# Decoder layer: self-attention, cross-attention and top-two mixture-of-experts feed-forward

A Trainium2 kernel in raw Bass, and a series of changes to it. Each change is traced through the code, then its result is given.

The kernel runs self-attention and cross-attention over four batches of 512 rows, routes every row to two of eight experts, and then works through 39 expert slots of 128 rows. For each slot SP loads weights and slot data, Tensor turns the rows and forms the hidden layer, ACT applies Gelu, and Tensor multiplies by the expert's second weights, using high and low parts that ACT and Vector make. Vector computes the routing steps, writes the slot plan in two parts (slots 0 to 16 early, 17 to 38 later) and scales each slot's output. Hidden, weight and output buffers alternate in pairs. Each engine has its own instruction stream, and counting semaphores such as `s_mm1`, `s_h`, `s_hl`, `s_wl`, `s_mm2` and `s_yw` order them.

## The inputs

The reference program's inputs, by name, type and shape:

~~~text
x: float32 [4, 512, 256]
ctx_1024: float32 [4, 64, 256]
L0_attn_w_q: float32 [256, 256]
L0_attn_w_k: float32 [256, 256]
L0_attn_w_v: float32 [256, 256]
L0_attn_w_o: float32 [256, 256]
L0_xattn_wq: float32 [256, 256]
L0_xattn_bq: float32 [256]
L0_xattn_wk: float32 [256, 256]
L0_xattn_bk: float32 [256]
L0_xattn_wv: float32 [256, 256]
L0_xattn_bv: float32 [256]
L0_xattn_wo: float32 [256, 256]
L0_xattn_bo: float32 [256]
L0_ffn_router_w: float32 [8, 256]
L0_ffn_w1: float32 [8, 1024, 256]
L0_ffn_w2: float32 [8, 256, 1024]
~~~

## The kernel

This version passes the check below. Parts that the changes do not touch are left out, as marked.

~~~python
from contextlib import ExitStack
import concourse.bass as bass
from concourse import mybir
F32 = mybir.dt.float32
BF16 = mybir.dt.bfloat16
F32R = mybir.dt.float32r
I32 = mybir.dt.int32
U32 = mybir.dt.uint32
ALU = mybir.AluOpType
ACT = mybir.ActivationFunctionType
AX = mybir.AxisListType
P = 128
NB, S, D = 4, 512, 256
H, HD = 16, 16
SC = 64
T = NB * S
NT = T // P
QT = S // P
KD = D // P
NE, FF = 8, 1024
KF = FF // P
HG = 4
NU = H // HG
VW = 32
SCALE = HD ** -0.5
EPS = 1e-5
Q_PART = (0, 1, 2, 0, 1, 0)
K_PART = (0, 0, 0, 1, 1, 2)
Q_RUNS = ((0, 3), (3, 2), (5, 1))
STACK_LOADS = len(Q_RUNS) + len(K_PART)
ROWS = HD * len(Q_PART)
MROWS = ROWS + 3
M3W = 96
CAP = T // P
NSLOT = (2 * T) // P + NE - 1
PAD_BLOCK = NE * CAP
EARLY = 2 * (NB - 1) * S // P - NE + 1
assert EARLY * P <= 2 * (NB - 1) * S - NE * (P - 1) + P - 1
META_GROUPS = ((0, 1), (1, 4), (4, 8), (8, 12), (12, EARLY), (EARLY, 20), (20, 24), (24, 28), (28, 32), (32, 36), (36, NSLOT))
assert all(hi == lo for (_, hi), (lo, _) in zip(META_GROUPS, META_GROUPS[1:]))
NO_TOKEN = 2 * T
HB = H // 2
NHB = 2 * NB
NUN = NB * NU
KBUF = 4
MT = HG * (S // P)
Q_IN = {1: 4, 3: 5, 5: 6, 7: 7}
K_IN = {2: 4, 4: 5, 6: 6, 8: 7}
V_IN = {3: (2, 0), 4: (2, 1), 5: (3, 0), 6: (3, 1)}
QK_AT, V_AT, TURN_AT, FIRST_TURN_AT = 3, 11, 7, 2
# ... lines 51 to 65 left out
NP = H // 2
MAXW = 3 * H
E_ORDER = tuple((ph, b) for ph in range(2) for b in range(4))
E_AT = {part: n for n, part in enumerate(E_ORDER)}
X_ORDER = ((0, 0), (0, 1), (0, 2), (1, 0), (0, 3), (1, 1), (1, 2), (1, 3))
X_AT = {part: n for n, part in enumerate(X_ORDER)}
NE_TILES = 2 * NT
RING = {use: n for n, use in enumerate(ring_order())}
def decoder_layer(nc, x, xT, ctxT, wqT, wkT, wvT, woT, xwq, xbq, xwk, xbk, xwv, xbv, xwo, xbo,
                  rwT, w1T, w2T, out):
    ctx = ExitStack()
    KB = 1024
    BASE = 16512
    R_CONST = BASE
    R_Q = R_CONST + 11 * KB + 768
    R_K = R_Q + 64 * KB
    R_V = R_K + 64 * KB
    R_O = R_V + 16 * KB
    R_P = R_O + 32 * KB
    R_END = R_P + 20 * KB
    assert R_END <= nc.sbuf_usable_end, (R_END, nc.sbuf_usable_end)
    place = {}
    def sb(name, cols, dt, region, rows=P):
        width = cols * (2 if dt == BF16 else 4)
        at = place.get(region, region)
        place[region] = at + (width + 31) // 32 * 32
        return nc.alloc_sbuf_tensor_at(name, [rows, cols], dt, offset=at)
    def sem(name):
        return ctx.enter_context(nc.semaphore(name))
    def ds(start, n):
        return slice(start, start + n) if isinstance(start, int) else bass.ds(start, n)
    identf = sb("identf", P, F32, R_CONST)
    identb = sb("identb", P, BF16, R_CONST)
# ... lines 99 to 107 left out
    steps1 = sb("steps1", CAP, F32, R_CONST, 1)
    numbers = sb("numbers", NSLOT, F32, R_CONST, 1)
    pad_meta = sb("pad_meta", 2 * (PAD_BLOCK + 1), F32, R_CONST)
    meta = [sb(f"meta{k}", 2 * NT, F32, R_CONST) for k in range(2)]
# ... lines 112 to 130 left out
    ends = sb("ends", NE, F32, R_CONST, 1)
    wide = sb("wide", NSLOT * NE, F32, R_CONST, 1)
    wide2 = sb("wide2", NSLOT * NE, F32, R_CONST, 1)
    planf = [sb(f"planf{i}", NSLOT, F32, R_CONST, 1) for i in range(3)]
    plan = [sb(f"plan{i}", NSLOT, I32, R_CONST, 1) for i in range(2)]
    nmx = [sb(f"nmx{i}", HG * QT, F32, R_CONST) for i in range(2)]
    mres = [sb(f"mres{i}", HG * QT, F32, R_CONST) for i in range(2)]
    m3 = [sb(f"m3_{i}", M3W, BF16, R_CONST) for i in range(2)]
    mT = [sb(f"mT{i}", P, BF16, R_CONST, 3 * HG * QT) for i in range(2)]
    assert place[R_CONST] <= R_Q
    qst = sb("qst", NB * H * S, BF16, R_Q, MROWS)
    kst = sb("kst", KBUF * HB * S, BF16, R_K, MROWS)
    vall = sb("vall", NT * D, F32, R_V)
    W_REG = R_K + 32 * KB
    place[W_REG] = W_REG
    parts = [[sb(f"parts{i}{n}", 3 * S, BF16, W_REG) for n in "qk"] for i in range(2)]
    tmp = [[sb(f"tmp{i}{n}", S, F32, W_REG) for n in "qk"] for i in range(2)]
# ... lines 148 to 151 left out
    wk_p = sb("wk_p", KD * D, F32, W_REG)
    assert place[W_REG] <= R_K + 64 * KB
    place[R_Q] = R_Q + 48 * KB
    xTb = [sb(f"xTb{b}", KD * S, F32, R_Q) for b in range(NB)]
    assert place[R_Q] <= R_K
    oT = sb("oT", NB * NU * S, F32, R_O)
    probs = [sb(f"probs{i}", S, F32, R_P) for i in range(8)]
    vu = [sb(f"vu{i}", QT * HG * VW, F32, R_P) for i in range(2)]
    wn = D * KD
    place[R_V] = R_V
    xr = sb("xr", NT * D, F32, R_V)
    LATE = R_K + 32 * KB
    place[LATE] = LATE
    wo_s = sb("wo_s", wn, F32, LATE)
    xwq_s = sb("xwq_s", wn, F32, LATE)
    xwo_s = sb("xwo_s", wn, F32, LATE)
    bo_s = sb("bo_s", D, F32, LATE)
    rw_s = sb("rw_s", KD * NE, F32, LATE)
    bq_s = sb("bq_s", KD, F32, LATE)
    bk_s = sb("bk_s", KD, F32, LATE)
    bq4_s = sb("bq4_s", KD, F32, LATE)
    kept = place[LATE]
    xwk_s = sb("xwk_s", wn, F32, LATE)
    xwv_s = sb("xwv_s", wn, F32, LATE)
    ctx_s = sb("ctx_s", wn, F32, LATE)
    bv_s = sb("bv_s", D, F32, LATE)
    assert place[LATE] <= R_K + 48 * KB
    place[LATE] = kept
    ybuf2 = [sb(f"ybuf2_{i}", D, F32, LATE) for i in range(QT)]
    xTs2 = sb("xTs2", KD * S, F32, LATE)
    assert place[LATE] <= R_K + 48 * KB
    def at_expert(e, name, cols, dt, rows=P):
        return sb(name, cols, dt, R_Q + 8 * KB * e, rows)
    EW = KF * D
    KW = NB * HB * SC
    place[R_K] = R_K
    for e in range(2, NE):
        place[R_Q + 8 * KB * e] = R_Q + 8 * KB * e
    k2h = [sb(f"k2h{m}", KW, F32R, R_K) for m in range(KD)]
    k2l = [sb("k2l0", KW, F32R, R_K), at_expert(5, "k2l1", KW, F32R)]
    v2bd = at_expert(2, "v2bd", NB * NP * 2 * VW, F32)
    v2all = at_expert(3, "v2all", NB * D, F32)
    q2t = at_expert(3, "q2t", KD * S, F32)
    qh = sb("qh", KD * S, F32R, R_K)
    ql = sb("ql", KD * S, F32R, R_K)
    assert place[R_K] <= LATE
    k2t = at_expert(4, "k2t", KD * NB * SC, F32)
    k2th = at_expert(4, "k2th", KD * NB * SC, F32R)
    k2tl = at_expert(4, "k2tl", KD * NB * SC, F32R)
    place[R_K], place[R_P] = R_K, R_P
    w2h = [sb(f"w2h{i}", EW, F32R, R_K) for i in range(2)]
    w2l = [sb(f"w2l{i}", EW, F32R, R_K) for i in range(2)]
    assert place[R_K] <= LATE
    hidh = [sb(f"hidh{i}", FF, F32R, R_P) for i in range(2)]
    hidl = [sb(f"hidl{i}", FF, F32R, R_P) for i in range(2)]
    assert place[R_P] <= R_END
    place[R_P] = R_P
    probs2 = [sb(f"probs2_{i}", S, F32, R_P) for i in range(NP)]
    nmx2 = sb("nmx2", H * QT, F32, R_P)
    mres2 = sb("mres2", H * QT, F32, R_P)
    m32 = sb("m32", QT * MAXW, BF16, R_P)
    mT2 = sb("mT2", S, BF16, R_P, MAXW)
    assert place[R_P] <= R_END
    Y_REG = R_K + 48 * KB
    osb = [sb(f"osb{i}", D, F32, Y_REG) for i in range(2)]
    o2 = [sb(f"o2_{i}", D, F32, Y_REG) for i in range(2)]
    ybuf = [[sb(f"ybuf{i}", D, F32, Y_REG) for i in range(QT)], ybuf2]
    xTs = [sb("xTs", KD * S, F32, Y_REG), xTs2]
    pick = sb("pick", NP * P, BF16, Y_REG, MAXW)
    mine = sb("mine", HB, F32, Y_REG)
    rec = [sb(f"rec{i}", H, F32, Y_REG) for i in range(2)]
    bst = [[sb(f"bst{ph}_{i}", 6, F32, Y_REG) for i in range(QT)] for ph in range(2)]
    mv = [sb(f"mv{ph}", 2 * QT, F32, Y_REG) for ph in range(2)]
    ve = [sb(f"ve{ph}", QT, F32, Y_REG) for ph in range(2)]
    nm = [sb(f"nm{ph}", QT, F32, Y_REG) for ph in range(2)]
    rstd = [sb(f"rstd{ph}", QT, F32, Y_REG) for ph in range(2)]
    nmr = [sb(f"nmr{ph}", QT, F32, Y_REG) for ph in range(2)]
    assert place[Y_REG] <= R_K + 64 * KB
    place[R_Q] = R_Q
    wexp = sb("wexp", NE * EW, F32, R_Q)
    place[R_O] = R_O
    w1c = [sb(f"w1c{i}", KD * FF, F32, R_O) for i in range(2)]
    hidT = [sb(f"hidT{i}", FF, F32, R_O) for i in range(2)]
    xt = [sb(f"xt{i}", D, F32, R_O) for i in range(2)]
    xtT = [sb(f"xtT{i}", D, F32, R_O) for i in range(2)]
    yw = [sb(f"yw{i}", D, F32, R_O) for i in range(2)]
    mt = sb("mt", 2 * NSLOT, F32, R_O)
    fst = [sb(f"fst{i}", 6, F32, R_O) for i in range(NT)]
    fmv = sb("fmv", 2 * NT, F32, R_O)
    fve = sb("fve", NT, F32, R_O)
    fnm = sb("fnm", NT, F32, R_O)
    frs = sb("frs", NT, F32, R_O)
    fmr = sb("fmr", NT, F32, R_O)
    assert place[R_O] <= R_P
    ps = ctx.enter_context(nc.psum_tensor("ps", [P, 8, 512], F32))
    scr = [nc.dram_tensor(f"scr{n}", [NHB, 3, P, S], BF16).ap() for n in "qk"]
    x2d = nc.dram_tensor("x2d", [T, D], F32).ap()
    acc = nc.dram_tensor("acc", [T, D], F32).ap()
    metas = nc.dram_tensor("metas", [(PAD_BLOCK + 1) * P, 2], F32).ap()
# ... lines 251 to 301 left out
    s_slot = sem("slots_ready")
    s_disp = [sem(f"metas_scattered_{i}") for i in range(2)]
    s_cnt = sem("count_matmul_ready")
    s_plan = sem("plan_step")
    s_planned = sem("plan_ready")
    s_we = sem("expert_weights_loaded")
    s_mt = [sem(f"meta_loaded_{n}") for n in range(len(META_GROUPS))]
    s_g = [sem(f"x_gathered_{n}") for n in range(2)]
    s_tpx = sem("tile_x_turned")
    s_xtT = sem("tile_x_copied")
    s_mm1 = sem("hidden_ready")
    s_h = sem("gelu_ready")
    s_hh = sem("gelu_high_ready")
    s_hl = sem("gelu_low_ready")
    s_wh = sem("w2_high_ready")
    s_wl = sem("w2_low_ready")
    s_w1c = [sem(f"w1_loaded_{k}") for k in range(2)]
    s_mm2 = sem("expert_out_ready")
    s_yw = sem("weighted_out_ready")
    s_sc = sem("outputs_added")
    s_fin = [sem(f"sums_loaded_{b}") for b in range(NB)]
    s_fs = sem("final_stats")
    s_fa = sem("final_mean_var")
    s_fm = sem("final_shift_ready")
    s_fv = sem("final_var_eps")
    s_xt0 = sem("gather_buffers_cleared")
    s_fr = sem("final_rstd_ready")
    s_fn = sem("final_normed")
# ... lines 330 to 351 left out
    def bank(n, k=1):
        return ps[:, n:n + k, :].rearrange("p a b -> p (a b)")
    FILLED = 21
    LG_STEP, SEL_STEP, POS_STEP, RT = 2, 17, 18, 21
    def slot_meta(t, c):
        return mt[:, 2 * t + c:2 * t + c + 1]
    block = ctx.enter_context(nc.Block())
    def ready(*use):
        return RING[use] + 1
    def ring_bank(*use):
        return RING[use] % 4
    def q_cols(w, h):
        return (w * HG + h) * S
    def k_cols(w, h):
        return (w * HG + h) % (KBUF * HB) * S
    def tiles_of(ph, b):
        return QT * E_AT[ph, b]
    def rows_of(ph, b):
        return QT * X_AT[ph, b]
    def router_bank(b):
        return 1 if b < NB - 1 else 7
    def ring2(i):
        return 6 - i % 2
    def third_part(engine, hb, qk):
        part = parts[hb % 2][qk]
        engine.tensor_tensor(part[:, 2 * S:3 * S], tmp[hb % 2][qk][:, :], part[:, S:2 * S],
                             ALU.subtract).then_inc(s_p3[hb % 2], 1)
    @block.sync
    def _(sp):
        def load_x(b):
            sp.dma_start(xTb[b][:, :].rearrange("p (k n) -> p k n", k=KD),
                         xT.rearrange("(k p) n -> p k n", p=P)[:, :, b * S:(b + 1) * S]).then_inc(s_xT[b], 16)
        def load_w(i, w_s, w):
            sp.dma_start(w_s[:, :].rearrange("p (k n) -> p k n", k=KD), w.rearrange("(k p) n -> p k n", p=P)).then_inc(s_w[i], 16)
# ... lines 386 to 393 left out
        def store_parts(hb):
            for qk in range(2):
                sp.wait_ge(s_p3[hb % 2], hb // 2 * 2 + qk + 1)
                sp.dma_start(scr[qk][hb].rearrange("r p t -> p r t"),
                             parts[hb % 2][qk][:, :].rearrange("p (r t) -> p r t", r=3)).then_inc(s_st[hb % 2][qk], 16)
# ... lines 399 to 417 left out
        def max_rows(w):
            sp.wait_ge(s_mfree, ready("turn", w))
            for r in range(3):
                sp.dma_start(qst[ROWS + r:ROWS + r + 1, q_cols(w, 0):q_cols(w + 1, 0)].rearrange("p (a t) -> p a t", t=P),
                             mT[w % 2][HG * QT * r:HG * QT * (r + 1), :]).then_inc(s_mrow[w % 2], 16)
# ... lines 423 to 443 left out
        def load_residual(b):
            sp.wait_ge(s_vu, 2 + NU * (b + 1))
            sl = slice(QT * b, QT * (b + 1))
            sp.dma_start(xr[:, :].rearrange("p (n d) -> p n d", d=D)[:, sl, :],
                         x.rearrange("(n p) d -> p n d", p=P)[:, sl, :]).then_inc(s_xr[b], 16)
# ... lines 449 to 462 left out
        def load_expert(e):
            sp.dma_start(wexp[:, ds(e * EW, KF * D)].rearrange("p (k n) -> p k n", k=KF),
                         w2T[ds(e, 1)].rearrange("e (k p) n -> p (e k) n", p=P)).then_inc(s_we, 16)
        x_v = xr[:, :].rearrange("p (n d) -> p n d", d=D)
        def store_x2(b):
            sp.wait_ge(s_xn, rows_of(1, b) + QT)
            for k, dst in enumerate((x2d, acc)):
                sp.dma_start(dst.rearrange("(n p) d -> p n d", p=P)[:, QT * b:QT * (b + 1), :],
                             x_v[:, QT * b:QT * (b + 1), :]).then_inc((s_x2, s_x2l)[b == NB - 1][k], 16)
# ... lines 472 to 483 left out
        def load_w1(t, j):
# ... lines 485 to 487 left out
            sp.dma_start(w1c[j % 2][:, :].rearrange("p (k f) -> p k f", k=KD),
                         w1T[ds(e, 1)].rearrange("e (k p) f -> p (e k) f", p=P)).then_inc(s_w1c[j % 2], 16)
        sp.wait_ge(s_on, NE_TILES)
        sp.wait_ge(s_planned, 1)
        sp.wait_ge(s_disp[0], 16 * 2 * QT * 2)
        sp.wait_ge(s_disp[1], 16 * 2 * QT)
        def load_meta(t, group):
            row = sp.value_load(plan[1][0:1, ds(t, 1)], min_val=0, max_val=PAD_BLOCK * P)
            sp.dma_start(mt[:, 2 * t:2 * t + 2], metas[ds(row, P), :]).then_inc(s_mt[group], 16)
        def load_metas(group):
            for t in range(*META_GROUPS[group]):
                load_meta(t, group)
# ... lines 500 to 505 left out
        for t in range(2, NSLOT):
            load_w1(t, t)
            for group, (lo, hi) in enumerate(META_GROUPS):
                if lo == EARLY and t == EARLY - 5:
                    sp.wait_ge(s_planned, 2)
                    sp.wait_ge(s_disp[1], 16 * 2 * QT * 2)
                if group > 2 and lo - 5 == t:
                    load_metas(group)
        sp.wait_ge(s_sc, 16 * NSLOT)
        acc_v, out_v = (a.rearrange("(n p) d -> p n d", p=P) for a in (acc, out))
        xr_v = xr[:, :].rearrange("p (n d) -> p n d", d=D)
# ... lines 517 to 523 left out
    def _(pool):
# ... lines 525 to 538 left out
        pool.wait_ge(s_m3, 2)
        def copy(to, of, start=0):
            v = one[start:start + of.shape[0], :]
            for _ in of.shape[2:]:
                v = v.unsqueeze(1)
            return pool.tensor_tensor(to, of, v.to_broadcast(list(of.shape)), ALU.mult)
# ... lines 545 to 547 left out
        def split_rest(hb, qk):
            pool.wait_ge(s_p2, 2 * hb + qk + 1)
            third_part(pool, hb, qk)
# ... lines 551 to 564 left out
        def max_parts(w):
# ... lines 566 to 570 left out
            pool.wait_ge(s_msplit, 3 * w + 1)
            pool.tensor_tensor(rs[:, :], mx[:, :], out3[:, 0, :], ALU.subtract).then_inc(s_msplit, 1)
            pool.wait_ge(s_msplit, 3 * w + 2)
            copy(out3[:, 1, :], rs[:, :]).then_inc(s_msplit, 1)
            pool.wait_ge(s_msplit, 3 * w + 3)
            pool.tensor_tensor(out3[:, 2, :], rs[:, :], out3[:, 1, :], ALU.subtract).then_inc(s_m3, 1)
        for hb in range(1, 4):
            for qk in range(2):
# ... lines 579 to 590 left out
        def fill(ins):
            filled[0] += 1
            ins.then_inc(s_fill, 1)
# ... lines 594 to 634 left out
        def k2_blocks(out, part, m):
            pool.tensor_tensor(out[:, :].rearrange("p (b h k) -> p b h k", h=HB, k=SC),
                               part[:, m * NB * SC:(m + 1) * NB * SC].rearrange("p (b k) -> p b k", k=SC).unsqueeze(2)
                               .to_broadcast([P, NB, HB, SC]),
                               mine[:, :].unsqueeze(1).unsqueeze(3).to_broadcast([P, NB, HB, SC]), ALU.mult).then_inc(s_k2l, 1)
# ... lines 640 to 647 left out
        def add_bias(b):
            pool.wait_ge(s_tp3, 2 * X_AT[0, b] + 2)
            v = xr[:, b * QT * D:(b + 1) * QT * D].rearrange("p (t n) -> p t n", t=QT)
            pool.tensor_tensor(v, v, bo_s[:, :].unsqueeze(1).to_broadcast([P, QT, D]), ALU.add).then_inc(s_xb, 1)
# ... lines 652 to 674 left out
        def known(t):
            return (NB - 1) * S if t < EARLY else T
        def checked(t):
            pool.reg_add(last_row, nothing, known(t) - 1)
            return dict(bounds_check=last_row, oob_is_err=False)
# ... lines 680 to 719 left out
    def _(act):
# ... lines 721 to 726 left out
        def part2(hb, qk):
            act.wait_ge(s_mfree, ready("qk"[qk], hb))
            act.activation(parts[hb % 2][qk][:, S:2 * S], tmp[hb % 2][qk][:, :], ACT.Copy).then_inc(s_p2, 1)
        def copy_o2(ph, b, t):
            n = tiles_of(ph, b) + t
            act.wait_ge(s_tp2, n + 1)
            act.activation(o2[n % 2][:, :], ps[:, 2, 0:D], ACT.Copy).then_inc(s_o2, 1)
        FIRST_O2 = {9: 0, 11: 1, 13: 2, 15: 3}
        def exps(u):
# ... lines 736 to 757 left out
        def copy_xT(ph, b, pair):
# ... lines 759 to 763 left out
            act.activation(xTs[ph][:, :].rearrange("p (k t) -> p k t", k=KD)[:, :, 2 * P * pair:2 * P * (pair + 1)],
                           ps[:, 4, :].rearrange("p (k t) -> p k t", k=KD), ACT.Copy).then_inc(s_xTs, 1)
        def normalise(ph, b):
            act.wait_ge(s_rstd, E_AT[ph, b] + 1)
# ... lines 768 to 771 left out
        def q2_out(b, m):
            act.wait_ge(s_q2, KD * b + m + 1)
            act.wait_ge(s_ql, b)
            act.activation(q2t[:, m * S:(m + 1) * S], ps[:, ring2(m), :], ACT.Identity, bias=bq4_s[:, m:m + 1],
                           scale=SCALE).then_inc(s_q2t, 1)
        def q2_high(b):
            act.wait_ge(s_q2t, KD * (b + 1))
            act.activation(qh[:, :], q2t[:, :], ACT.Copy).then_inc(s_qh, 1)
        def exp2(b, p):
            act.wait_ge(s_e2, NP * b + p + 1)
            if b > 0:
                act.wait_ge(s_pv2, NU * (b - 1) + p // 2 + 1)
            act.activation(probs2[p][:, :], ps[:, ring2(p), :], ACT.Exp).then_inc(s_exp2, 1)
        def o2_out(b, g):
            act.wait_ge(s_pv2, NU * b + g + 1)
            act.activation(oT[:, (NU * b + g) * S:(NU * b + g + 1) * S], ps[:, 7, :], ACT.Copy).then_inc(s_oev2, 1)
        def router_exp(b):
            act.wait_ge(s_rt, RT * b + LG_STEP)
            act.activation(pr[:, :], lg[:, :], ACT.Exp).then_inc(s_rx, 1)
# ... lines 791 to 871 left out
        normalise(1, 3)
        def copy_xtT(t, j):
            act.wait_ge(s_tpx, t + 1)
            act.activation(xtT[j % 2][:, :], ps[:, 6, 0:D], ACT.Copy).then_inc(s_xtT, 1)
        copy_xtT(0, 0)
        copy_xT(1, 3, 0)
        copy_xT(1, 3, 1)
        copy_xtT(1, 1)
        router_exp(3)
        act.activation(ahead[:, 2:3], ahead[:, 1:2], ACT.Gelu)
        def gelu(t, j):
            act.wait_ge(s_mm1, t + 1)
            if not (isinstance(t, int) and t < 2):
                act.wait_ge(s_hl, t - 1)
            act.activation(hidT[j % 2][:, :], bank(2 * (j % 2), 2), ACT.Gelu).then_inc(s_h, 1)
        def gelu_high(t, j):
            act.wait_ge(s_h, t + 1)
            if not (isinstance(t, int) and t < 2):
                act.wait_ge(s_mm2, t - 1)
            act.activation(hidh[j % 2][:, :], hidT[j % 2][:, :], ACT.Copy).then_inc(s_hh, 1)
        def w2_high(t, j):
            e = act.value_load(plan[0][0:1, ds(t, 1)], min_val=0, max_val=NE - 1)
            if not (isinstance(t, int) and t < 2):
                act.wait_ge(s_mm2, t - 1)
            act.activation(w2h[j % 2][:, :], wexp[:, ds(e * EW, EW)], ACT.Copy).then_inc(s_wh, 1)
        act.wait_ge(s_planned, 1)
        act.wait_ge(s_we, 16 * NE)
        w2_high(0, 0)
        gelu(0, 0)
        gelu_high(0, 0)
        w2_high(1, 1)
        def slot_front(t, j):
            last = isinstance(t, int)
            if not (last and t + 1 >= NSLOT):
                gelu(t + 1, j + 1)
            if not (last and t + 2 >= NSLOT):
                copy_xtT(t + 2, j + 2)
            if not (last and t + 1 >= NSLOT):
                gelu_high(t + 1, j + 1)
            if not (last and t + 2 >= NSLOT):
                w2_high(t + 2, j + 2)
        for t in range(4):
            slot_front(t, t)
        with act.Fori(1, EARLY // 4 - 1) as i:
            for j in range(4):
                slot_front(4 * i + j, j)
        act.wait_ge(s_planned, 2)
        with act.Fori(EARLY // 4 - 1, NSLOT // 4) as i:
            for j in range(4):
                slot_front(4 * i + j, j)
        for t in range(NSLOT // 4 * 4, NSLOT):
            slot_front(t, t)
        for n in range(NT - QT):
            act.wait_ge(s_fm, n // QT + 1)
            act.activation(xr[:, n * D:(n + 1) * D], xr[:, n * D:(n + 1) * D], ACT.Identity, bias=fmr[:, n:n + 1],
                           scale=frs[:, n:n + 1]).then_inc(s_fn, 1)
    @block.vector
    def _(dve):
        def rest_of_part1(hb, qk):
            dve.wait_ge(s_p1, 2 * hb + qk + 1)
            if hb >= 2:
                dve.wait_ge(s_p3[hb % 2], hb // 2 * 2)
            dve.scalar_tensor_tensor(
                out=tmp[hb % 2][qk][:, :], in0=ps[:, ring_bank("qk"[qk], hb), :],
                scalar=SCALE if qk == 0 else 1.0, in1=parts[hb % 2][qk][:, 0:S],
                op0=ALU.mult, op1=ALU.subtract).then_inc(s_mfree, 1)
        def v_out(b, i):
            dve.wait_ge(s_mready, ready("v", b, i))
            dve.tensor_copy(vall[:, (b * QT + 2 * i) * D:(b * QT + 2 * i + 2) * D],
                            ps[:, ring_bank("v", b, i), :]).then_inc(s_mfree, 1)
# ... lines 942 to 991 left out
        def context_k():
# ... lines 993 to 998 left out
            dve.wait_ge(s_k2p, 1)
            dve.tensor_tensor(k2tl[:, :], k2t[:, :], k2th[:, :], ALU.subtract).then_inc(s_k2p, 1)
        def k2_high_blocks(m):
            dve.wait_ge(s_fill, FILLED)
# ... lines 1003 to 1055 left out
        def q2_low(b):
            dve.wait_ge(s_qh, b + 1)
            dve.tensor_tensor(ql[:, :], q2t[:, :], qh[:, :], ALU.subtract).then_inc(s_ql, 1)
        def row_max2(b, i):
            t, m = i // KD, i % KD
            dve.wait_ge(s_m2r, NP * b + i + 1)
            dve.tensor_reduce(nmx2[:, t * H + m * HB:t * H + (m + 1) * HB], ps[:, ring2(i), :].rearrange("p (h k) -> p h k", k=SC),
                              AX.X, ALU.max, negate=True).then_inc(s_m2f, 1)
        def max2_parts(b):
# ... lines 1065 to 1068 left out
            dve.wait_ge(s_m2s, 3 * b + 1)
            dve.tensor_tensor(mres2[:, :], nmx2[:, :], out3[:, :, 0], ALU.subtract).then_inc(s_m2s, 1)
            dve.wait_ge(s_m2s, 3 * b + 2)
            dve.tensor_copy(out3[:, :, 1], mres2[:, :]).then_inc(s_m2s, 1)
            dve.wait_ge(s_m2s, 3 * b + 3)
            dve.tensor_tensor(out3[:, :, 2], mres2[:, :], out3[:, :, 1], ALU.subtract).then_inc(s_m2p, 1)
        def max2_T(b):
            dve.wait_ge(s_m2t, b + 1)
            dve.wait_ge(s_exp2, NP * b)
            dve.tensor_copy(mT2[:, :], ps[:, 7, :].bitcast(BF16)[0:MAXW, 0:S]).then_inc(s_m2c, 1)
        def v3(t):
            return t[:, :].rearrange("p (t e) -> p t e", e=NE)
        def over_experts(v):
            return v.unsqueeze(2).to_broadcast([P, QT, NE])
        def over_tiles(v):
            return v.unsqueeze(1).to_broadcast([P, QT, NE])
        def choice(k):
            return top[:, k * QT * NE:(k + 1) * QT * NE].rearrange("p (t e) -> p t e", e=NE)
        done = [0]
        def step(ins):
            done[0] += 1
            ins.then_inc(s_rt, 1)
            dve.wait_ge(s_rt, done[0])
# ... lines 1092 to 1098 left out
        def probabilities(b):
            dve.wait_ge(s_rx, b + 1)
            step(dve.tensor_reduce(rsum[:, :], v3(pr), AX.X, ALU.add))
            step(dve.reciprocal(rsum[:, :], rsum[:, :]))
            step(dve.tensor_tensor(v3(pr), v3(pr), over_experts(rsum[:, :]), ALU.mult))
        def choose(b, k):
            weight = meta[k][:, :].rearrange("p (n c) -> p n c", c=2)[:, QT * b:QT * (b + 1), 1]
            step(dve.tensor_reduce(weight, v3(pr), AX.X, ALU.max))
            step(dve.tensor_tensor(v3(same), v3(pr), over_experts(weight), ALU.is_equal))
            step(dve.tensor_tensor(v3(same), v3(same), over_tiles(falling[:, :]), ALU.mult))
            step(dve.tensor_reduce(first[:, :], v3(same), AX.X, ALU.max))
            step(dve.tensor_tensor(choice(k), over_tiles(falling[:, :]), over_experts(first[:, :]), ALU.is_equal))
        def second_choice(b):
            step(dve.scalar_tensor_tensor(out=v3(pr), in0=choice(0), scalar=-2.0, in1=v3(pr), op0=ALU.mult, op1=ALU.add))
            choose(b, 1)
            step(dve.tensor_tensor(v3(sel), choice(0), choice(1), ALU.add))
            assert done[0] == RT * b + SEL_STEP
        def slots(b):
            dve.wait_ge(s_pos, b + 1)
            step(dve.tensor_tensor(v3(pos), ps[:, router_bank(b), 64:64 + QT * NE].rearrange("p (t e) -> p t e", e=NE),
                                   over_tiles(first_row[:, :]), ALU.add))
            assert done[0] == RT * b + POS_STEP
            step(dve.tensor_tensor(prod[:, :].rearrange("p (k a) -> p k a", k=2), top[:, :].rearrange("p (k a) -> p k a", k=2),
                                   pos[:, :].unsqueeze(1).to_broadcast([P, 2, QT * NE]), ALU.mult))
            if b >= 2:
                dve.wait_ge(s_disp[b % 2], 16 * 2 * QT * (b // 2))
            with nc.allow_low_precision(reason="row numbers are whole"):
                dve.tensor_reduce(slot[b % 2][:, :], prod[:, :].rearrange("p (a e) -> p a e", e=NE), AX.X, ALU.add).then_inc(s_slot, 1)
            step(dve.tensor_reduce(more[:, :], sel[:, :].rearrange("p (t e) -> p e t", e=NE), AX.X, ALU.add))
            step(dve.tensor_tensor(base[:, :], base[:, :], more[:, :], ALU.add))
            assert done[0] == RT * (b + 1)
        dve.wait_ge(s_fill, FILLED)
        planned = [0]
        def plan_step(ins):
            planned[0] += 1
            ins.then_inc(s_plan, 1)
            dve.wait_ge(s_plan, planned[0])
        w3 = wide[:, 0:NE * CAP].rearrange("p (e j) -> p e j", j=CAP)
        w2 = wide[:, 0:NE * NE].rearrange("p (e j) -> p e j", j=NE)
        def tiles_before(tiles):
            plan_step(dve.tensor_tensor(w2, upto[:, :].rearrange("p (e j) -> p e j", j=NE),
                                        tiles.unsqueeze(1).to_broadcast([1, NE, NE]), ALU.mult))
            plan_step(dve.tensor_reduce(ends[:, :], w2, AX.X, ALU.add))
        def slot_plan(lo, hi, skipped):
# ... lines 1143 to 1149 left out
            plan_step(dve.tensor_scalar(planf[0][:, 0:n], planf[0][:, 0:n], float(NE - 1), None, ALU.min))
            plan_step(dve.tensor_copy(plan[0][:, lo:hi], planf[0][:, 0:n]))
            plan_step(dve.tensor_tensor(wt2, wt, spare[:, :].unsqueeze(1).to_broadcast(tne), ALU.mult))
            plan_step(dve.tensor_reduce(planf[1][:, 0:n], wt2, AX.X, ALU.add))
            plan_step(dve.scalar_tensor_tensor(out=planf[1][:, 0:n], in0=planf[1][:, 0:n], scalar=skipped,
                                               in1=numbers[:, 0:n], op0=ALU.add, op1=ALU.add))
            plan_step(dve.tensor_scalar(planf[2][:, 0:n], planf[1][:, 0:n], float(PAD_BLOCK), float(P), ALU.min, ALU.mult))
            dve.tensor_copy(plan[1][:, lo:hi], planf[2][:, 0:n]).then_inc(s_planned, 1)
        def plan_early():
            dve.wait_ge(s_cnt, 1)
# ... lines 1160 to 1164 left out
            plan_step(dve.tensor_scalar(spare[:, :], ntile[:, :], -1.0, float(CAP), ALU.mult, ALU.add))
            slot_plan(0, EARLY, 0.0)
            plan_step(dve.tensor_tensor(room[:, :], ntile[:, :], ends[:, :], ALU.subtract))
            plan_step(dve.tensor_scalar(room[:, :], room[:, :], float(EARLY), 0.0, ALU.add, ALU.max))
            plan_step(dve.tensor_tensor(done_early[:, 0:NE], room[:, :], ntile[:, :], ALU.min))
        def plan_rest():
            dve.wait_ge(s_cnt, 2)
            plan_step(dve.tensor_copy(cnt[:, :], ps[0:1, 7, 128:128 + NE]))
            plan_step(dve.tensor_tensor(w3, cnt[:, :].unsqueeze(2).to_broadcast([1, NE, CAP]),
                                        steps[:, :].unsqueeze(1).to_broadcast([1, NE, CAP]), ALU.is_gt))
            plan_step(dve.tensor_reduce(ntile[:, :], w3, AX.X, ALU.add))
            plan_step(dve.tensor_tensor(room[:, :], ntile[:, :], done_early[:, 0:NE], ALU.subtract))
            tiles_before(room[:, :])
            plan_step(dve.tensor_scalar(spare[:, :], ntile[:, :], -1.0, float(CAP), ALU.mult, ALU.add))
            plan_step(dve.tensor_tensor(spare[:, :], spare[:, :], done_early[:, 1:NE + 1], ALU.add))
            slot_plan(EARLY, NSLOT, done_early[:, 0:1])
        def stage(n):
            e1, x, e2, r = (n - k if 0 <= n - k < NB else None for k in (-1, 1, 2, 3))
# ... lines 1183 to 1225 left out
            if r is not None:
                slots(r)
            if e2 is not None:
                norm_o(1, e2, 3)
# ... lines 1230 to 1235 left out
        def last_cross():
# ... lines 1237 to 1257 left out
            second_choice(1)
            slots(1)
            router_logits(2)
            probabilities(2)
            choose(2, 0)
            second_choice(2)
        def last_end():
            norm_o(1, 3, 0)
            slots(2)
            norm_o(1, 3, 1)
            plan_early()
            norm_o(1, 3, 2)
            add_residual(1, 3, 0)
            norm_o(1, 3, 3)
            for t in range(1, QT):
                add_residual(1, 3, t)
        last_cross()
        last_end()
        router_logits(3)
        probabilities(3)
        choose(3, 0)
        second_choice(3)
        def weigh(t):
            dve.wait_ge(s_mm2, t + 1)
            if t >= 2:
                dve.wait_ge(s_sc, 16 * (t - 1))
            dve.tensor_scalar(yw[t % 2][:, :], ps[:, 4 + t % 2, 0:D], slot_meta(t, 1), None, ALU.mult).then_inc(s_yw, 1)
        def gelu_low(t):
            dve.wait_ge(s_hh, t + 1)
            if t >= 2:
                dve.wait_ge(s_mm2, t - 1)
            dve.tensor_tensor(hidl[t % 2][:, :], hidT[t % 2][:, :], hidh[t % 2][:, :], ALU.subtract).then_inc(s_hl, 1)
        def w2_low(t):
            e = dve.value_load(plan[0][0:1, t:t + 1], min_val=0, max_val=NE - 1)
            dve.wait_ge(s_wh, t + 1)
            dve.tensor_tensor(w2l[t % 2][:, :], wexp[:, ds(e * EW, EW)], w2h[t % 2][:, :], ALU.subtract).then_inc(s_wl, 1)
        dve.wait_ge(s_planned, 1)
        w2_low(0)
        gelu_low(0)
        slots(3)
        w2_low(1)
        gelu_low(1)
        for group, (lo, hi) in enumerate(META_GROUPS):
            dve.wait_ge(s_mt[group], 16 * (hi - lo))
            for t in range(lo, hi):
                weigh(t)
                if t + 2 < NSLOT:
                    w2_low(t + 2)
                    gelu_low(t + 2)
                if t == 1:
                    plan_rest()
                if t + 2 == EARLY - 1:
                    dve.wait_ge(s_planned, 2)
        for b in range(NB):
            tiles = range(QT * b, QT * (b + 1))
            sl = slice(QT * b, QT * (b + 1))
            dve.wait_ge(s_fin[b], 16)
            for n in tiles:
                dve.bn_stats(fst[n][:, :], xr[:, n * D:(n + 1) * D]).then_inc(s_fs, 1)
            dve.wait_ge(s_fs, QT * (b + 1))
            for n in tiles:
                dve.bn_aggr(fmv[:, 2 * n:2 * n + 2], fst[n][:, :]).then_inc(s_fa, 1)
            dve.wait_ge(s_fa, QT * (b + 1))
            mean, var = (fmv[:, :].rearrange("p (t c) -> p t c", c=2)[:, sl, c] for c in range(2))
            dve.tensor_scalar(fve[:, sl], var, EPS, None, ALU.add).then_inc(s_fv, 1)
# ... lines 1323 to 1328 left out
    def _(pe):
        def ring_free(*use):
            n = RING[use]
            if n >= 4:
                pe.wait_ge(s_mfree, n - 3)
# ... lines 1334 to 1436 left out
        HALVES = (3, 4, 3, 3, 3)
        FIRST_END = {5: 0, 7: 1, 9: 2, 11: 3, 13: 4, 15: 5}
        def unit(u):
            w, at, turned = u + 2, 0, False
            pe.wait_ge(s_mrow[u % 2], 48 * (u // 2 + 1) + 16 * (u % 2))
            for kt in range(QT):
# ... lines 1443 to 1503 left out
        def max2_tile(b, i):
# ... lines 1505 to 1511 left out
            pe.matmul(ps[:, ring2(i), :], high, k2l[m][:, keys], start=False, stop=False)
            pe.matmul(ps[:, ring2(i), :], low, k2h[m][:, keys], start=False, stop=True).then_inc(s_m2r, 1)
        def max2_turn(b):
            pe.wait_ge(s_m2p, b + 1)
# ... lines 1516 to 1520 left out
        def exp2_tile(b, p):
# ... lines 1522 to 1530 left out
            pe.matmul(ps[:, ring2(p), :], k2l[m][:, at:at + P], high, start=False, stop=False)
            pe.matmul(ps[:, ring2(p), :], pick[:, p * P:(p + 1) * P], mT2[:, :], start=False, stop=True).then_inc(s_e2, 1)
        def pv2(b, g):
            pe.wait_ge(s_exp2, NP * b + 2 * g + 2)
# ... lines 1535 to 1540 left out
        def logits(b, tiles):
            pe.wait_ge(s_xTs, 2 * X_AT[1, b] + 2)
            if b > 0:
                pe.wait_ge(s_rt, RT * (b - 1) + POS_STEP)
            for t in tiles:
                for k in range(KD):
                    mm = pe.matmul(ps[:, router_bank(b), t * NE:(t + 1) * NE], xTs[1][:, k * S + t * P:k * S + (t + 1) * P],
                                   rw_s[:, k * NE:(k + 1) * NE], start=(k == 0), stop=(k == KD - 1))
            mm.then_inc(s_lg, 1)
        def positions(b):
            pe.wait_ge(s_rt, RT * b + SEL_STEP)
            at = 64
            pe.matmul(ps[:, router_bank(b), at:at + QT * NE], ltri[:, :], sel[:, :], start=True, stop=False)
            for t in range(QT - 1):
                pe.matmul(ps[:, router_bank(b), at + (t + 1) * NE:at + QT * NE].rearrange("p (t e) -> p t e", e=NE), onesb[:, :],
                          sel[:, t * NE:(t + 1) * NE].unsqueeze(1).to_broadcast([P, QT - 1 - t, NE]), start=False, stop=False)
            pe.matmul(ps[:, router_bank(b), at:at + QT * NE].rearrange("p (t e) -> p t e", e=NE), onesb[:, :],
                      base[:, :].unsqueeze(1).to_broadcast([P, QT, NE]), start=False, stop=True).then_inc(s_pos, 1)
        pe.wait_ge(s_fill, FILLED)
        pe.wait_ge(s_k2h, KD)
# ... lines 1561 to 1564 left out
            def e1_step(step):
                if e1 is not None:
                    end_step(0, e1, step)
            def e2_step(step):
                if e2 is not None:
                    end_step(1, e2, step)
# ... lines 1571 to 1659 left out
        def count(b, at, col):
            pe.wait_ge(s_rt, RT * (b + 1))
            pe.matmul(ps[:, at, col:col + NE], onesb[:, :], base[:, :], start=True, stop=True).then_inc(s_cnt, 1)
# ... lines 1663 to 1671 left out
        def turn_tile(t, j, turn):
            pe.wait_ge(s_g[j % 2], 16 * (turn + 1))
            if not (isinstance(t, int) and t == 0):
                pe.wait_ge(s_xtT, t)
            for k in range(KD):
                mm = pe.transpose(ps[:, 6, k * P:(k + 1) * P], xt[j % 2][:, k * P:(k + 1) * P], identf[:, :])
            mm.then_inc(s_tpx, 1)
        def hidden(t, j, turn):
            pe.wait_ge(s_w1c[j % 2], 16 * (turn + 1))
            pe.wait_ge(s_xtT, t + 1)
            if not (isinstance(t, int) and t < 2):
                pe.wait_ge(s_h, t - 1)
            for f in range(KF):
                for k in range(KD):
                    mm = pe.matmul(ps[:, 2 * (j % 2) + f // 4, f % 4 * P:(f % 4 + 1) * P],
                                   w1c[j % 2][:, k * FF + f * P:k * FF + (f + 1) * P], xtT[j % 2][:, k * P:(k + 1) * P],
                                   start=(k == 0), stop=(k == KD - 1))
            mm.then_inc(s_mm1, 1)
        def expert_out(t, j):
            if not (isinstance(t, int) and t < 2):
                pe.wait_ge(s_yw, t - 1)
            pe.wait_ge(s_hl, t + 1)
            pe.wait_ge(s_wl, t + 1)
            for f in range(KF):
                high, low = (of[j % 2][:, f * P:(f + 1) * P] for of in (hidh, hidl))
                w_high, w_low = (of[j % 2][:, f * D:(f + 1) * D] for of in (w2h, w2l))
                pe.matmul(ps[:, 4 + j % 2, 0:D], high, w_high, start=(f == 0), stop=False)
                pe.matmul(ps[:, 4 + j % 2, 0:D], high, w_low, start=False, stop=False)
                mm = pe.matmul(ps[:, 4 + j % 2, 0:D], low, w_high, start=False, stop=(f == KF - 1))
            mm.then_inc(s_mm2, 1)
        def tile(t, j, i):
            last = isinstance(t, int)
            if not (last and t + 1 >= NSLOT):
                hidden(t + 1, j + 1, 2 * i + (j + 1) // 2)
            if not (last and t + 2 >= NSLOT):
                turn_tile(t + 2, j, 2 * i + j // 2 + 1)
            expert_out(t, j)
        pe.wait_ge(s_planned, 1)
        pe.wait_ge(s_y, NE_TILES)
        pe.wait_ge(s_o2, NE_TILES)
        turn_tile(0, 0, 0)
        turn_x(1, 3, 0)
        turn_x(1, 3, 1)
        pe.wait_ge(s_rt, RT * (NB - 1))
        hidden(0, 0, 0)
        turn_tile(1, 1, 0)
        logits(3, range(QT))
        hidden(1, 1, 0)
        pe.wait_ge(s_xTs, 2 * len(E_ORDER))
        expert_out(0, 0)
        turn_tile(2, 0, 1)
        positions(3)
        tile(1, 1, 0)
        count(3, 7, 128)
        for j in range(2, 4):
            tile(j, j, 0)
        with pe.Fori(1, NSLOT // 4) as i:
            for j in range(4):
                tile(4 * i + j, j, i)
        for t in range(NSLOT // 4 * 4, NSLOT):
            tile(t, t % 4, t // 4)
    ctx.close()
def kernel(x, ctx_1024, L0_attn_w_q, L0_attn_w_k, L0_attn_w_v, L0_attn_w_o, L0_xattn_wq, L0_xattn_bq, L0_xattn_wk,
           L0_xattn_bk, L0_xattn_wv, L0_xattn_bv, L0_xattn_wo, L0_xattn_bo, L0_ffn_router_w, L0_ffn_w1, L0_ffn_w2):
    import numpy as np
    import concourse.bacc as bacc
    from concourse.bass_utils import run_bass_kernel_spmd
    x = np.asarray(x)
    rows = x.reshape(T, D)
# ... lines 1741 to 1749 left out
    arrays = {f"in_{n}": np.ascontiguousarray(a) for n, a in arrays.items()}
    nc = bacc.Bacc("TRN2", target_bir_lowering=False, num_devices=1)
    args = {n[3:]: nc.dram_tensor(n, a.shape, mybir.dt.from_np(a.dtype), kind="ExternalInput").ap()
            for n, a in arrays.items()}
    args["out"] = nc.dram_tensor("out_rows", [T, D], F32, kind="ExternalOutput").ap()
# ... lines 1755 to 1758 left out
~~~

## The check

Each version is built for the chip and then run in the instruction-level simulator with its race detector on. The run must end, and the outputs must be finite and agree with the reference within bounds. A version can fail by a data race (a PSUM bank conflict among them), a semaphore race, a deadlock, NaN or inf, wrong values, a read of memory that it has not written, or a refusal by the build. The simulator fills memory that was never written with NaN and refuses most reads of bytes that still belong to an earlier tile.

## Change 1, to the kernel above

~~~diff
--- before.py
+++ after.py
@@ -1291,7 +1291,6 @@
             e = dve.value_load(plan[0][0:1, t:t + 1], min_val=0, max_val=NE - 1)
             dve.wait_ge(s_wh, t + 1)
             dve.tensor_tensor(w2l[t % 2][:, :], wexp[:, ds(e * EW, EW)], w2h[t % 2][:, :], ALU.subtract).then_inc(s_wl, 1)
-        dve.wait_ge(s_planned, 1)
         w2_low(0)
         gelu_low(0)
         slots(3)
@@ -1718,6 +1717,7 @@
         logits(3, range(QT))
         hidden(1, 1, 0)
         pe.wait_ge(s_xTs, 2 * len(E_ORDER))
+        pe.wait_ge(s_we, 16 * NE)
         expert_out(0, 0)
         turn_tile(2, 0, 1)
         positions(3)
@@ -1725,7 +1725,11 @@
         count(3, 7, 128)
         for j in range(2, 4):
             tile(j, j, 0)
-        with pe.Fori(1, NSLOT // 4) as i:
+        with pe.Fori(1, EARLY // 4) as i:
+            for j in range(4):
+                tile(4 * i + j, j, i)
+        pe.wait_ge(s_planned, 2)
+        with pe.Fori(EARLY // 4, NSLOT // 4) as i:
             for j in range(4):
                 tile(4 * i + j, j, i)
         for t in range(NSLOT // 4 * 4, NSLOT):
~~~

The change drops the Vector wait on `s_planned` before `w2_low(0)`, adds a Tensor wait on `s_we` before `expert_out(0, 0)`, and splits the Tensor loop at `EARLY // 4` with a wait for `s_planned` 2. Two things are to be checked: whether the write of `plan[0]` is complete before the `value_load` in `w2_low(0)`, and whether `plan_rest` can bring `s_planned` to 2 without needing tiles behind the new wait.

`slot_plan` stores expert numbers with `plan_step(dve.tensor_copy(plan[0][:, lo:hi], planf[0][:, 0:n]))`, and `plan_step` then executes `dve.wait_ge(s_plan, planned[0])`. `plan_early()` runs this for columns 0 to 16 inside `last_end()`, ahead of `w2_low(0)` on Vector. Vector has therefore waited for the write that its `value_load` reads. Only the later copy into `plan[1]` raises `s_planned`, and `w2_low` does not read `plan[1]`.

Vector calls `plan_rest()` after `weigh(1)`, `w2_low(3)` and `gelu_low(3)`. From Tensor these need `s_mm2` 2, `s_cnt` 2, `hidden(3, ...)` and `turn_tile(4, ...)`. They come from `expert_out(0, 0)`, `tile(1, 1, 0)`, `count(3, 7, 128)` and `tile(2, 2, 0)`, while the new wait stands behind tiles 4 to 15. So `s_planned` reaches 2 without any tile behind the wait. The loops cover 4 to 15, 16 to 35 and 36 to 38 once each.

The wait on `s_we` asks for 128. `expert_out(0, 0)` already needs `s_wl` 1, hence `s_wh` 1, which ACT raises only behind `act.wait_ge(s_we, 16 * NE)`. It adds no new dependence.

Verdict: it passes the check.

Result: the version passed the check.

## Change 2, to the kernel above

~~~diff
--- before.py
+++ after.py
@@ -1277,6 +1277,7 @@
         probabilities(3)
         choose(3, 0)
         second_choice(3)
+        slots(3)
         def weigh(t):
             dve.wait_ge(s_mm2, t + 1)
             if t >= 2:
@@ -1291,10 +1292,8 @@
             e = dve.value_load(plan[0][0:1, t:t + 1], min_val=0, max_val=NE - 1)
             dve.wait_ge(s_wh, t + 1)
             dve.tensor_tensor(w2l[t % 2][:, :], wexp[:, ds(e * EW, EW)], w2h[t % 2][:, :], ALU.subtract).then_inc(s_wl, 1)
-        dve.wait_ge(s_planned, 1)
         w2_low(0)
         gelu_low(0)
-        slots(3)
         w2_low(1)
         gelu_low(1)
         for group, (lo, hi) in enumerate(META_GROUPS):
~~~

The change moves `slots(3)` from after `gelu_low(0)` to directly after `second_choice(3)` and removes the Vector wait on `s_planned` before `w2_low(0)`. Two things are to be checked: whether `positions(3)` can raise `s_pos` for `slots(3)` before `w2_low(0)` and `gelu_low(0)` have run, and whether the write of `plan[0]` is complete before the `value_load` in `w2_low(0)`.

`slots(3)` begins with `dve.wait_ge(s_pos, b + 1)`, so it needs `s_pos` at 4. Each `positions(b)` adds 1, and blocks 0 to 2 give 3. On Tensor, `positions(3)` is issued after `expert_out(0, 0)` and `turn_tile(2, 0, 1)`. `expert_out(0, 0)` executes `pe.wait_ge(s_hl, t + 1)` and `pe.wait_ge(s_wl, t + 1)`, both for 1.

The first increment of `s_hl` comes from `gelu_low(0)` and the first of `s_wl` from `w2_low(0)`. Both now follow `slots(3)` in Vector's stream. Vector holds at `s_pos` 3 against 4, so it never issues them. Tensor holds at `s_hl` 0 against 1, so it never issues `positions(3)`. The increment that each engine owes the other stands behind its own wait, and the circle is closed.

At the second place, `plan_step` follows the copy into `plan[0]` with `dve.wait_ge(s_plan, planned[0])` during `plan_early()`, which precedes all of this. The value that `w2_low(0)` would load is complete, so the removed wait does no harm. The moved call alone leaves Tensor and Vector waiting for each other.

Verdict: it deadlocks.

Result: the version deadlocked.

~~~text
DeadlockException: Deadlock detected!
simulate(): machine quiescent with 9 timeline(s) still parked — deadlock:
  Core 0: PE waits for DVE, DVE waits for PE.
  The program has branches, so an instruction said to be still to come may never run.
  Core 0: PE is stuck at I-8869 (EventSemaphore, just before kernel.py:1697): gelu_low_ready (Sem183) is 0 and must be >= 1. DVE I-5236 (TensorTensor, kernel.py:1290) would add 1, but comes 11 instructions after I-5208, where DVE is stuck; 38 more instructions would add to it.
  Core 0: DVE is stuck at I-5208 (TensorTensor, kernel.py:1118): positions_ready (Sem157) is 3 and must be >= 4. PE I-8903 (Matmult, kernel.py:1556) would add 1, but comes 32 instructions after I-8869, where PE is stuck.
[cut]
~~~

## Change 3, to the kernel above

~~~diff
--- before.py
+++ after.py
@@ -1291,10 +1291,8 @@
             e = dve.value_load(plan[0][0:1, t:t + 1], min_val=0, max_val=NE - 1)
             dve.wait_ge(s_wh, t + 1)
             dve.tensor_tensor(w2l[t % 2][:, :], wexp[:, ds(e * EW, EW)], w2h[t % 2][:, :], ALU.subtract).then_inc(s_wl, 1)
-        dve.wait_ge(s_planned, 1)
         w2_low(0)
         gelu_low(0)
-        slots(3)
         w2_low(1)
         gelu_low(1)
         for group, (lo, hi) in enumerate(META_GROUPS):
~~~

The change deletes the Vector wait on `s_planned` before `w2_low(0)` and the call `slots(3)` between `gelu_low(0)` and `w2_low(1)`. Two things are to be checked: whether every wait on `s_rt` and `s_slot`, including that of `count(3, 7, 128)`, is still reached by the increments that remain, and whether the write of `plan[0]` is complete before the `value_load` in `w2_low(0)`.

Each `step` adds 1 to `s_rt`, and a block takes `RT` = 21 steps. `second_choice(3)` asserts `RT * b + SEL_STEP`, which is 63 + 17 = 80. The remaining four steps, 81 to 84, are those of `slots(3)`: `pos`, `prod`, `more` and `base`. With the call deleted, `s_rt` stays at 80 through the slot loop, and `s_slot` has the increments of blocks 0 to 2 only, which is 3.

Tensor passes `positions(3)`, which needs 80, and `tile(1, 1, 0)`. It then meets `count(3, 7, 128)`, whose `pe.wait_ge(s_rt, RT * (b + 1))` asks for 84. Four increments are missing, so Tensor stops there. `tile(2, ...)` is never issued and `hidden(3, ...)` never raises `s_mm1` to 4. ACT stops in `gelu` for slot 3, `s_hh` stays at 3, and Vector stops in `gelu_low(3)`, ahead of `plan_rest()`.

The second place is sound: `plan_step` waits on `s_plan` after the copy into `plan[0]`, inside `plan_early()`, before `w2_low(0)` loads column 0. The deadlock comes from the deleted routing steps.

Verdict: it deadlocks.

Result: the version deadlocked.

~~~text
DeadlockException: Deadlock detected!
simulate(): machine quiescent with 7 timeline(s) still parked — deadlock:
  The program has branches, so an instruction said to be still to come may never run.
  Core 0: PL is stuck at I-2088 (RegisterMove, just before kernel.py:656): slots_ready (Sem158) is 3 and must be >= 4. Everything found on this core that adds to it has run; DVE I-5089 (TensorReduce, kernel.py:1126) is the last in program order.
  Core 0: PE is stuck at I-8943 (Matmult, kernel.py:1660): routing_step (Sem156) is 80 and must be >= 84. Everything found on this core that adds to it has run; DVE I-5205 (TensorTensor, kernel.py:1114) is the last in program order.
[cut]
~~~

## Change 4, to the kernel above

~~~diff
--- before.py
+++ after.py
@@ -227,6 +227,7 @@
     rstd = [sb(f"rstd{ph}", QT, F32, Y_REG) for ph in range(2)]
     nmr = [sb(f"nmr{ph}", QT, F32, Y_REG) for ph in range(2)]
     assert place[Y_REG] <= R_K + 64 * KB
+    EW = KF * D
     place[R_Q] = R_Q
     wexp = sb("wexp", NE * EW, F32, R_Q)
     place[R_O] = R_O
@@ -1291,7 +1292,6 @@
             e = dve.value_load(plan[0][0:1, t:t + 1], min_val=0, max_val=NE - 1)
             dve.wait_ge(s_wh, t + 1)
             dve.tensor_tensor(w2l[t % 2][:, :], wexp[:, ds(e * EW, EW)], w2h[t % 2][:, :], ALU.subtract).then_inc(s_wl, 1)
-        dve.wait_ge(s_planned, 1)
         w2_low(0)
         gelu_low(0)
         slots(3)
~~~

The change defines `EW` a second time just before `wexp` is placed and removes the Vector wait on `s_planned` before `w2_low(0)`. Two things are to be checked: whether the write of `plan[0]` is complete before the `value_load` in `w2_low(0)`, and whether the second `EW` equals the one by which `w2h` and `w2l` were sized.

`w2_low(0)` loads column 0 of `plan[0]`, which `slot_plan(0, EARLY, 0.0)` writes inside `plan_early()`. The Trainium skill (VectorE: DVE Perf Modes) says program order alone does not make such a read safe on the same engine. Here the write is wrapped in `plan_step`, which executes `dve.wait_ge(s_plan, planned[0])` right after it. The column is complete before Vector moves on.

The removed wait was for one further instruction, the copy of `planf[2]` into `plan[1]`. SP reads `plan[1]` behind its own `sp.wait_ge(s_planned, 1)`. `plan_rest()` rewrites `planf[2]` only after Vector's wait for `s_mt[0]` at 16, and `load_meta` raises that after SP has passed `s_planned` 1. Both orders remain. `wexp` is covered too: `w2_low(0)` waits for `s_wh` 1, which ACT raises behind `s_we` 128.

Both definitions read `EW = KF * D`, which is 8 × 256 = 2048. `w2h` and `w2l` hold 2048 columns, and `wexp` holds 16384, or 64 KiB, from `R_Q` to `R_K`. With `e` at most 7, `ds(e * EW, EW)` ends at 16384 and fits both buffers.

Verdict: it passes the check.

Result: the version passed the check.

## Change 5, on top of change 4

~~~diff
--- before.py
+++ after.py
@@ -1292,6 +1292,7 @@
             e = dve.value_load(plan[0][0:1, t:t + 1], min_val=0, max_val=NE - 1)
             dve.wait_ge(s_wh, t + 1)
             dve.tensor_tensor(w2l[t % 2][:, :], wexp[:, ds(e * EW, EW)], w2h[t % 2][:, :], ALU.subtract).then_inc(s_wl, 1)
+        dve.wait_ge(s_planned, 1)
         w2_low(0)
         gelu_low(0)
         slots(3)
~~~

The change puts a Vector wait for `s_planned` to reach 1 in front of `w2_low(0)`. Two things are to be checked: whether the increment of `s_planned` in `plan_early` comes from an instruction that can complete before Vector reaches this wait, and whether `w2_low(0)` and `gelu_low(0)` still run early enough for `expert_out(0, 0)` to proceed to `positions(3)`, on which `slots(3)` waits.

`slot_plan` ends with `dve.tensor_copy(plan[1][:, lo:hi], planf[2][:, 0:n]).then_inc(s_planned, 1)`. `plan_early()` reaches it inside `last_end()`, long before the new wait in Vector's stream. Its outside condition, `dve.wait_ge(s_cnt, 1)`, is passed at the start of `plan_early()`, and its input `planf[2]` was finished under a `plan_step`. The copy is already issued and can complete by itself, so Vector's wait for 1 is met.

Behind the wait the order is `w2_low(0)`, `gelu_low(0)`, `slots(3)`. `w2_low(0)` needs `s_wh` 1 from `w2_high(0, 0)`, which ACT issues after `s_planned` 1 and `s_we` 128. `gelu_low(0)` needs `s_hh` 1, which goes back through `gelu(0, 0)` to `hidden(0, 0, 0)`, issued by Tensor before `expert_out(0, 0)`. So `s_wl` and `s_hl` both reach 1 with `slots(3)` still to come.

`expert_out(0, 0)` then proceeds. `positions(3)` finds `s_rt` at 80 after `second_choice(3)` and raises `s_pos` to 4, and `slots(3)` goes through. None of these waits depends on an instruction behind itself.

Verdict: it passes the check.

Result: the version passed the check.
